# A change to a kernel

A Trainium2 kernel in raw Bass. Each change is traced through the code before it is run; then its result is given, and at the end why.

## The inputs

From the reference program:

~~~python
kernel_name = 'mk_prb_d2_jaxref_r4_8b3d3a'
~~~

The reference program's inputs, by name, type and shape:

~~~text
L0_attn_x: float32 [8, 1024, 256]
L0_attn_Wq: float32 [256, 256]
L0_attn_Wk: float32 [256, 256]
L0_attn_Wv: float32 [256, 256]
L0_attn_Wo: float32 [256, 256]
L0_ffn_W_gate: float32 [256, 8]
L0_ffn_b_gate: float32 [8]
L0_ffn_W1: float32 [8, 256, 256]
L0_ffn_b1: float32 [8, 256]
L0_ffn_W2: float32 [8, 256, 256]
L0_ffn_b2: float32 [8, 256]
L1_attn_Wq: float32 [256, 256]
L1_attn_Wk: float32 [256, 256]
L1_attn_Wv: float32 [256, 256]
L1_attn_Wo: float32 [256, 256]
L1_attn_bo: float32 [256]
L1_ffn_We: float32 [8, 256, 256]
L1_ffn_be: float32 [8, 256]
L1_ffn_Wg: float32 [256, 8]
L1_ffn_bg: float32 [8]
~~~

## The kernel

This version passes the check below. Parts that the changes do not touch are left out, as marked.

~~~python
from contextlib import ExitStack
import concourse.bass as bass
from concourse import mybir
F32 = mybir.dt.float32
BF16 = mybir.dt.bfloat16
ALU = mybir.AluOpType
ACT = mybir.ActivationFunctionType
AX_X = mybir.AxisListType.X
P = 128
BANK = 512
NB, T, D = 8, 1024, 256
H, DH = 16, 16
E = 8
GR = 16
EPS = 1e-5
TINY = 1e-12
LOWEST = -3.0e38
LAYERS = 2
NT = T // P
KD = D // P
GH = 4
NG = H // GH
HS = 32
VW = DH + 1
VROW = H * VW + HS - VW
CH = T // BANK
STACK = 6 * DH
Q_PARTS = (0, 0, 0, 1, 1, 2)
K_PARTS = (0, 1, 2, 0, 1, 0)
MROWS = 2
SROWS = STACK + MROWS
HT = NT // CH
NSETS = CH * NG
UNITS = [(n, k) for n in range(NSETS) for k in range((n // NG + 1) * HT)]
NU = len(UNITS)
FIRST = [next(u for u in range(NU) if UNITS[u][0] == n) for n in range(NSETS)]
LAST = [max(u for u in range(NU) if UNITS[u][0] == n) for n in range(NSETS)]
DRAIN = 4
def pieces_of(n):
    c = n % NSETS // NG
    return [(j, t, a, min(a + BANK, (t + 1) * P)) for a in range(0, (c + 1) * BANK, BANK)
            for j in range(GH) for t in range(c * HT, (c + 1) * HT)]
NPIECES = ([4] * 8 + [0] * 2 + [6, 6, 6, 7, 7] + [5] * 6 + [2] + [5] * 4 + [4] * 3 + [4] * 8 + [0]
           + [4] * 4 + [0] + [4] * 4 + [0])
STREAM = [(n, k) for n in range(2, NSETS + 2) for k in range(len(pieces_of(n)))]
assert len(NPIECES) == NU and sum(NPIECES) == len(STREAM)
TURNS = {}
for n in range(2, NSETS + 2):
    end = 1 + sum(1 for m, _ in STREAM if m <= n)
    TURNS[next(s for s in range(NU) if sum(NPIECES[:s + 1]) >= end - 1) + 1] = n
QUANTA = CH * E * KD
LAG = 3
NHALVES = 2 * QUANTA + LAG
CHUNK_HALVES = QUANTA + LAG
X_FULL = 25
def spread(first, last, count, light):
    n = [1 if s in light else 0 for s in range(first, last + 1)]
    rest, free = count - sum(n), [k for k, a in enumerate(n) if a == 0]
    for m, k in enumerate(free):
        n[k] = (m + 1) * rest // len(free) - m * rest // len(free)
    return n
HALVES = ([0] * 3 + spread(3, X_FULL, CHUNK_HALVES, (3, 4, 5, 6, 7, 8, 9))
          + spread(X_FULL + 1, NU - 1, NHALVES - CHUNK_HALVES, (30, 31, 32, 33, 45)))
assert len(HALVES) == NU and sum(HALVES) == NHALVES and max(HALVES) <= 2
OT0, Y0 = LAST[NG - 1] + 3, X_FULL + 2
LN0, XT0, PROJ0, V0 = Y0 + 1, Y0 + 2, (30, 31, 32, 33), (45, 45, 46, 47)
GATES, GATE_ROWS = (0, 12), (1, 13)
LN1, XT1, PROJ1, V1 = 4, 5, (6, 6, 7, 7), (8, 9, 10, 11)
OT1, Y1 = LAST[NSETS - 1] + 3, LAST[NSETS - 1] + 4
WB_FIRST = (3, 18)
NP = 2 * KD
def now(l, s):
    return [(0, NU + s), (1, s)] if l == 1 and s < DRAIN else [(l, s)]
def unit(l, s):
    return s if l >= 0 and 0 <= s < NU else None
def bundle(l, s):
    if not 0 <= s < NU:
        return []
    a = sum(NPIECES[:s])
    return [(n, k) for n, k in STREAM[a:a + NPIECES[s]] if l >= 0 or n >= NSETS]
def turned(l, s):
    n = TURNS.get(s)
    return n if n is not None and (l >= 0 or n >= NSETS) else None
def halves(l, s):
    a = sum(HALVES[:s])
    return list(range(a, a + HALVES[s])) if l >= 0 and 0 <= s < NU else []
def begun(l, s):
    return [p // 2 for p in halves(l, s) if p % 2 == 1 and p < 2 * QUANTA]
def experts_done(l, s):
    for p in halves(l, s):
        if (p - LAG + 1) % QUANTA == 0 and p >= LAG:
            return (p - LAG) // QUANTA
    return None
def ends_set(s):
    return LAST.index(s) if s in LAST else None
def projections(l, s):
    return ([(1, n, l) for n, at_step in enumerate(PROJ1) if at_step == s and l >= 0]
            + [(0, n, l + 1) for n, at_step in enumerate(PROJ0) if at_step == s])
# ... lines 99 to 106 left out
def is_diag(u):
    n, k = UNITS[u]
    return k >= n // NG * HT
DIAG_NO = {u: n for n, u in enumerate(u for u in range(NU) if is_diag(u))}
NDIAG = len(DIAG_NO)
BEFORE = [(-1, s) for s in range(LN0, NU)]
BODY = [(l, s) for l in range(LAYERS) for s in range(NU + (DRAIN if l == LAYERS - 1 else 0))]
def uses():
    mx, st, begin = {}, {}, {}
    for part in (BEFORE, BODY):
        for l, s in part:
            if s == 0:
                begin[l] = (len(mx), len(st))
            for n, k in bundle(l, s):
                mx[l, "max", n, k] = len(mx)
            if unit(l, s) is not None:
                for j in range(GH):
                    st[l, "unit", s, j] = len(st)
            for r, d in now(l, s):
                if turned(r, d) is not None:
                    mx[r, "turn", turned(r, d)] = len(mx)
                if r >= 0 and ends_set(d - 2) is not None:
                    mx[r, "out", ends_set(d - 2)] = len(mx)
                for c, at_step in enumerate((OT0, OT1)):
# ... lines 131 to 148 left out
MX, ST, BEGIN = uses()
LOOP_MX, LOOP_ST = BEGIN[0]
NMX, NST = len(MX) - LOOP_MX, len(ST) - LOOP_ST
assert LOOP_MX % 2 == LOOP_ST % 2 == NMX % 2 == NST % 2 == 0
NY = 2 * CH
def attention_moe_kernel(nc, A, out):
    ctx = ExitStack()
    with ctx:
        def sb(name, shape, dt=F32):
            return ctx.enter_context(nc.sbuf_tensor(name, shape, dt))
        def sem(name):
            return ctx.enter_context(nc.semaphore(name))
# ... lines 161 to 164 left out
        bg = [sb(f"bg{l}", [P, E]) for l in range(LAYERS)]
# ... lines 166 to 172 left out
        parts = sb("parts", [P, KD, 2, 3, BANK], BF16)
        rest = sb("rest", [P, 2, BANK])
# ... lines 175 to 201 left out
        mT = sb("mT", [MROWS * GH * HT, P], BF16)
        graw = sb("graw", [P, NT, E])
        gs = sb("gs", [P, NT, E])
        gtot = sb("gtot", [P, NT])
        ginv = sb("ginv", [P, NT])
        rank = graw
        gate = sb("gate", [P, NT, GR])
        cgt = sb("cgt", [P, HT, E, E])
        cge = sb("cge", [P, HT, E, E])
        earlier = sb("earlier", [P, E, E])
        qk_dram = nc.dram_tensor("qk_parts", (CH, KD, 2, 3, P, BANK), BF16, kind="Internal").ap()
        gate_dram = nc.dram_tensor("gate_rows", (CH, E, BANK), F32, kind="Internal").ap()
        def bank(name):
            return ctx.enter_context(nc.psum_tensor(name, [P, BANK], F32))
# ... lines 216 to 219 left out
        py = [bank(f"py{n}") for n in range(2)]
        w_attn = [sem(f"w_attn{l}") for l in range(LAYERS)]
# ... lines 222 to 227 left out
        mx_full = sem("mx_full")
        mx_read = sem("mx_read")
        st_full = sem("st_full")
        st_read = sem("st_read")
        parts_ready = sem("parts_ready")
# ... lines 233 to 236 left out
        logits_ready = sem("logits_ready")
        gexp_ready = sem("gexp_ready")
        gate_ready = sem("gate_ready")
# ... lines 240 to 242 left out
        mrow_loaded = sem("mrow_loaded")
# ... lines 244 to 249 left out
        hs_used = sem("hs_used")
        y_read = sem("y_read")
        hi_ready = sem("hi_ready")
        mid_ready = sem("mid_ready")
# ... lines 254 to 258 left out
        def at(i, l, per_round, n):
            return i * (LAYERS * per_round) + (l * per_round + n)
        def apart(eng):
            eng.sem_inc(waits_passed, 1)
        def mx_no(i, *key):
            return i * NMX + MX[key]
        def st_no(i, *key):
            return i * NST + ST[key]
        def mx_done(i, *key):
            return mx_no(i, *key) + 3
        def st_done(i, *key):
            return st_no(i, *key) + 3
        def own_chain(eng, s, per_iter):
            count, before = [0], [0]
            def link(i, ins):
                count[0] += 1
                ins.then_inc(s, 1)
                eng.wait_ge(s, i * per_iter + (before[0] + count[0]))
                apart(eng)
            def enter_loop():
                before[0], count[0] = count[0], 0
            def leave_loop():
                assert count[0] == per_iter, (count, per_iter)
# ... lines 282 to 284 left out
            def load(dst, src, s):
                sp.dma_start(dst, src).then_inc(s, 16)
# ... lines 287 to 394 left out
        def _(pool):
# ... lines 396 to 418 left out
            pool.memset(mrest[:], 0.0).then_inc(consts, 1)
            def deviations(i, l, c):
                ts = slice(c * HT, (c + 1) * HT)
                pool.wait_ge(stat_ready, at(i, l, CH, c + 1))
                apart(pool)
                link(i, pool.tensor_scalar(rstd[:, ts], mv[:, ts, 1], EPS, None, ALU.add))
                pool.tensor_tensor(rstd[:, ts], rstd[:, ts], half[:, 0:HT], ALU.pow).then_inc(rstd_ready, 1)
            def split_maxima(i, l, n):
                pool.wait_ge(mx_read, mx_done(i, l, "max", n, len(pieces_of(n)) - 1))
                apart(pool)
                m = GH * HT
                link(i, pool.tensor_scalar(mrest[:], rmax[:, n % 2], -1.0, None, ALU.mult))
                link(i, pool.tensor_copy(mparts[:, 0:m], mrest[:]))
                link(i, pool.tensor_tensor(mrest[:], mrest[:], mparts[:, 0:m], ALU.subtract))
                pool.tensor_copy(mparts[:, m:2 * m], mrest[:]).then_inc(msplit_ready, 1)
            def spread_gates(i, l, n):
                c = n // E
                if n % E == 0:
                    pool.wait_ge(gate_stored[c], at(i, l, 16, 16))
                    apart(pool)
                last = 2 * (n - 4) + 2 if n >= 4 else 0
                pool.wait_ge(hs_ready, at(i, l, QUANTA, 2 + last))
                apart(pool)
                pool.dma_start(wb[:, n % 4], gate_dram[c, n % E].partition_broadcast(P)
                               ).then_inc(wb_loaded[n % 4], 16)
            def gate_rows(i, l, q):
                c, e, k = q // (E * KD), q // KD % E, q % KD
                n = c * E + e
                pool.wait_ge(wb_loaded[n % 4], at(i, l, 64, 16 * (n // 4 + 1)))
                pool.wait_ge(hs_used, at(i, l, QUANTA, q + 1))
                if l == 0:
                    pool.wait_ge(h_read, i * QUANTA + (q + 2))
                    src = hid[:, q % 2]
                else:
                    src = xnT[:, k, c * BANK:(c + 1) * BANK]
                pool.tensor_tensor(hs[:, (l * QUANTA + q) % 3], src, wb[:, n % 4], ALU.mult).then_inc(hs_ready, 1)
            spread_at = {}
            for l in range(LAYERS):
                for n in range(CH * E):
                    free = 0
                    if n >= 4:
                        free = next(s for s in range(NU) if 2 * (n - 4) + 1 in begun(l, s))
                    spread_at.setdefault((l, max(free, WB_FIRST[n // E])), []).append(n)
            def step(i, l, s):
                for r, d in now(l, s):
                    if turned(r, d) is not None:
                        split_maxima(i, r, turned(r, d))
                for q in begun(l, s):
                    gate_rows(i, l, q)
                for c, n, r in projections(l, s - 1):
                    pool.wait_ge(mid_ready, at(i, r, CH * NP, c * NP + n + 1))
                    pool.tensor_tensor(parts[:, n // 2, n % 2, 2], rest[:, n % 2], parts[:, n // 2, n % 2, 1],
                                       ALU.subtract).then_inc(parts_ready, 1)
                if unit(l, s) is not None and is_diag(s):
                    pool.wait_ge(st_read, st_done(i, l, "unit", s, GH - 1))
                    apart(pool)
                    tri = probs[:, s % 2, :, 0:P]
                    pool.affine_select(out=tri, in_=tri, compare_op=ALU.is_ge, fill=0.0, base=0,
                                       pattern=[[0, GH], [1, P]], channel_multiplier=-1).then_inc(masked, 1)
                if s == LN1 and l >= 0:
                    deviations(i, l, 1)
                if s == LN0:
                    deviations(i, l + 1, 0)
                for n in spread_at.get((l, s), []):
                    spread_gates(i, l, n)
            for l, s in BEFORE:
# ... lines 485 to 491 left out
        def _(act):
            act.wait_ge(consts, 1)
            for col, (s, n) in enumerate(((st_read, 2), (h_read, 1), (o_read, 1))):
                act.activation(graw[:, 0, col:col + 1], half[:, 0:1], ACT.Exp).then_inc(s, n)
            load = lambda dst, src, s: act.dma_start(dst, src).then_inc(s, 16)
            for dst, src in ((w1, A["w1"]), (w2, A["w2"])):
                load(dst[:], src.rearrange("e (k p) n -> p e k n", p=P), w_moe[0])
# ... lines 499 to 505 left out
            load(we[:], A["we"].rearrange("e (k p) n -> p e k n", p=P), w_moe[1])
            def full(i, *key):
                act.wait_ge(st_full, st_no(i, *key) + 1)
                return pst[ST[key] % 2]
            def exponentials(i, l, s, j):
                w = unit_cols(s)[1]
                if j == 0:
                    act.wait_ge(probs_used, at(i, l, NU, s + 1))
                ps = full(i, l, "unit", s, j)
                act.activation(probs[:, s % 2, j, 0:w], ps[:, 0:w], ACT.Exp, scale=DH ** -0.5).then_inc(st_read, 1)
            def hidden(i, l, p):
                if l == 0 and p % 2 == 1 and p < 2 * QUANTA:
                    q = p // 2
                    act.wait_ge(h_full, i * QUANTA + (q + 1))
                    act.wait_ge(hs_ready, at(i, 0, QUANTA, q + 1))
                    act.wait_ge(w_moe[0], 48)
                    act.activation(hid[:, q % 2], ph[:], ACT.Relu,
                                   bias=b1[:, q // KD % E, q % KD:q % KD + 1]).then_inc(h_read, 1)
            def step(i, l, s):
                ps = halves(l, s)
                if unit(l, s) is not None:
                    exponentials(i, l, s, 0)
                for p in ps[:1]:
                    hidden(i, l, p)
                if unit(l, s) is not None:
                    exponentials(i, l, s, 1)
                for p in ps[1:]:
                    hidden(i, l, p)
                for r, d in now(l, s):
                    n = ends_set(d - 1)
                    if r >= 0 and n is not None:
                        act.wait_ge(probs_used, at(i, r, NU, 2 + d))
                        act.activation(oraw[:], po[:], ACT.Copy).then_inc(o_read, 1)
                if l == 1 and s in GATES:
                    c = GATES.index(s)
                    act.wait_ge(logits_ready, i * CH + (c + 1))
                    act.activation(graw[:, c * HT:(c + 1) * HT], gs[:, c * HT:(c + 1) * HT],
                                   ACT.Exp).then_inc(gexp_ready, 1)
                for c, n, r in projections(l, s - 1):
                    act.wait_ge(mx_read, mx_done(i, l, "proj", c, n))
                    act.activation(parts[:, n // 2, n % 2, 1], rest[:, n % 2], ACT.Copy).then_inc(mid_ready, 1)
                if unit(l, s) is not None:
                    exponentials(i, l, s, 2)
                    exponentials(i, l, s, 3)
                for r, d in now(l, s):
                    for c, at_step in enumerate((OT0, OT1)):
                        if r >= 0 and d == at_step:
                            if (r, c) in ((0, 0), (1, 1)):
                                act.wait_ge(stored[1 - c], i * 16 + (1 + 16 * c))
                            for k in range(KD):
                                ps = full(i, r, "oT", c, k)
                                act.activation(attn[:, k], ps[:], ACT.Copy).then_inc(st_read, 1)
                    for c, at_step in enumerate((XT0, XT1)):
                        if d == at_step and (r >= 0 or c == 0):
                            for k in range(KD):
                                ps = full(i, r, "xT", c, k)
                                act.activation(xnT[:, k, c * BANK:(c + 1) * BANK], ps[:],
                                               ACT.Copy).then_inc(st_read, 1)
                    for c, n, r1 in projections(r, d):
                        if (r, c) != (-1, 0):
                            act.wait_ge(qk_stored[n // 2], at(i, r1, CH * 32, c * 32))
                        act.wait_ge(mx_full, mx_no(i, r, "proj", c, n) + 1)
                        act.activation(parts[:, n // 2, n % 2, 0], pmx[MX[r, "proj", c, n] % 2][:],
                                       ACT.Copy).then_inc(hi_ready, 1)
                    for t, _ in value_tiles(r, d):
                        ps = full(i, r, "v", t)
                        dst = v[:, t, 0:H * VW].rearrange("p (h d) -> p h d", d=VW)[:, :, 0:DH]
                        act.activation(dst, ps[:, 0:D].rearrange("p (h d) -> p h d", d=DH), ACT.Copy)
                        act.activation(graw[:, t], ps[:, D:D + E], ACT.Copy).then_inc(st_read, 1)
            for l, s in BEFORE:
                step(0, l, s)
# ... lines 577 to 580 left out
        def _(dve):
# ... lines 582 to 584 left out
            link, enter_loop, leave_loop = own_chain(dve, dve_done, LAYERS * (CH + 5 * CH + 2 * NSETS) + 7 * CH)
            def full(i, *key):
                dve.wait_ge(mx_full, mx_no(i, *key) + 1)
                return pmx[MX[key] % 2]
            def statistics(i, c):
                for t in range(c * HT, (c + 1) * HT):
                    ins = dve.bn_stats(stats[:, t], x[:, t])
                link(i, ins)
                for t in range(c * HT, (c + 1) * HT):
                    ins = dve.bn_aggr(mv[:, t], stats[:, t])
                ins.then_inc(stat_ready, 1)
            def normalise(i, l, c):
                dve.wait_ge(rstd_ready, at(i, l, CH, c + 1))
                for t in range(c * HT, (c + 1) * HT):
                    dve.tensor_scalar(xn[:, t - c * HT], x[:, t], mv[:, t, 0:1], rstd[:, t:t + 1], ALU.subtract,
                                      ALU.mult).then_inc(xn_ready, 1)
            def maximum(i, l, n, k):
                j, t, a, b = pieces_of(n)[k]
                col = j * HT + t % HT
                if k == 0 and (l, n) not in ((-1, NSETS), (-1, NSETS + 1)):
                    dve.wait_ge(msplit_ready, at(i, l, NSETS, n - 1))
                    apart(dve)
                src = full(i, l, "max", n, k)[:, 0:b - a]
                if b < (t + 1) * P:
                    dve.tensor_reduce(rmax0[:, col:col + 1], src, AX_X, ALU.max).then_inc(mx_read, 1)
                else:
                    apart(dve)
                    if a:
                        dve.wait_ge(mx_read, mx_done(i, l, "max", n, k - GH * HT))
                        apart(dve)
                    dve.tensor_tensor_reduce(
                        out=src, in0=src, in1=mask[:, BANK - (b - a):BANK], op0=ALU.add,
                        op1=ALU.max, scale=1.0, scalar=rmax0[:, col:col + 1] if a else LOWEST,
                        accum_out=rmax[:, n % 2, col:col + 1]).then_inc(mx_read, 1)
            def begin_gates(i, l, c):
                ts = slice(c * HT, (c + 1) * HT)
                if c == 0:
                    dve.wait_ge(st_read, i * NST + (BEGIN[l][1] + 2))
                else:
                    dve.wait_ge(st_read, st_done(i, l, "v", NT - 1))
                dve.wait_ge(w_attn[l], 96)
                link(i, dve.tensor_tensor(gs[:, ts], graw[:, ts], bg[l][:].unsqueeze(1).broadcast_to([P, HT, E]),
                                          ALU.add))
                if l == 1:
                    link(i, dve.tensor_reduce(gtot[:, ts], gs[:, ts], AX_X, ALU.max))
                    dve.tensor_tensor(gs[:, ts], gs[:, ts], gtot[:, ts].unsqueeze(2).broadcast_to([P, HT, E]),
                                      ALU.subtract).then_inc(logits_ready, 1)
            def end_gates(i, l, c):
                ts = slice(c * HT, (c + 1) * HT)
                tile_e = lambda a: a[:, ts].unsqueeze(2).broadcast_to([P, HT, E])
                value, picked = gs[:, ts], gate[:, ts, 0:E]
                if l == 1:
                    dve.wait_ge(gexp_ready, i * CH + (c + 1))
                    link(i, dve.tensor_reduce(gtot[:, ts], graw[:, ts], AX_X, ALU.add))
                    link(i, dve.reciprocal(ginv[:, ts], gtot[:, ts]))
                    link(i, dve.tensor_tensor(value, graw[:, ts], tile_e(ginv), ALU.mult))
                other = value.unsqueeze(2).broadcast_to([P, HT, E, E])
                own = value.unsqueeze(3).broadcast_to([P, HT, E, E])
                dve.tensor_tensor(cgt[:], other, own, ALU.is_gt)
                link(i, dve.tensor_tensor(cge[:], other, own, ALU.is_ge))
                link(i, dve.tensor_tensor(cge[:], cge[:], earlier[:].unsqueeze(1).broadcast_to([P, HT, E, E]),
                                          ALU.mult))
                link(i, dve.tensor_tensor(cgt[:], cgt[:], cge[:], ALU.max))
                link(i, dve.tensor_reduce(rank[:, ts], cgt[:], AX_X, ALU.add))
                pick = dve.scalar_tensor_tensor(out=picked, in0=rank[:, ts], scalar=1.5, in1=value,
                                                op0=ALU.is_lt, op1=ALU.mult)
                if l == 1:
                    link(i, pick)
                    link(i, dve.tensor_reduce(gtot[:, ts], picked, AX_X, ALU.add))
                    link(i, dve.reciprocal(ginv[:, ts], gtot[:, ts]))
                    pick = dve.tensor_tensor(picked, picked, tile_e(ginv), ALU.mult)
                pick.then_inc(gate_ready, 1)
            def attention_output(i, l, n):
                g, c = n % NG, n // NG
                if n == NG:
                    dve.wait_ge(st_full, st_no(i, l, "oT", 0, KD - 1) + 1)
                src = full(i, l, "out", n)[:].rearrange("p (t h d) -> p t h d", h=GH, d=HS)
                total = osum[:, n % 2]
                link(i, dve.tensor_scalar(total, src[:, :, :, DH], TINY, None, ALU.max))
                link(i, dve.reciprocal(total, total))
                dst = otok[:, :, g * GH * DH:(g + 1) * GH * DH]
                dve.tensor_tensor(dst.rearrange("p t (h d) -> p t h d", d=DH), src[:, :, :, 0:DH],
                                  total.unsqueeze(3).broadcast_to([P, HT, GH, DH]),
                                  ALU.mult).then_inc(mx_read, 1)
            def add_attention(i, l, c):
                if l == LAYERS - 1:
                    dve.wait_ge(mx_full, mx_no(i, l, "y", 2 * c + 1) + 1)
                for b in range(2 * c, 2 * c + 2):
                    ps = full(i, l, "y", b)
                    rows = slice(2 * b, 2 * b + 2)
                    dst = x[:, rows] if l == 0 else result[:, 2 * b - c * HT:2 * b - c * HT + 2]
                    dve.tensor_tensor(dst.rearrange("p t d -> p (t d)"), ps[:],
                                      x[:, rows].rearrange("p t d -> p (t d)"), ALU.add).then_inc(mx_read, 1)
            def add_experts(i, l, c):
                dve.wait_ge(hs_used, at(i, l, QUANTA, 3 + (c + 1) * E * KD))
                for b in range(2):
                    t = c * HT + b * 2
                    dve.tensor_tensor(x[:, t:t + 2].rearrange("p t d -> p (t d)"), py[b][:],
                                      x[:, t:t + 2].rearrange("p t d -> p (t d)"), ALU.add).then_inc(y_read, 1)
            def step(i, l, s):
                if s == XT0:
                    normalise(i, l + 1, 0)
                if s == XT1 and l >= 0:
                    normalise(i, l, 1)
                if l >= 0 and s in GATES:
                    begin_gates(i, l, GATES.index(s))
                for n, k in bundle(l, s):
                    maximum(i, l, n, k)
                if experts_done(l, s) is not None:
                    add_experts(i, l, experts_done(l, s))
                for r, d in now(l, s):
                    n = turned(r, d)
                    if n is not None:
                        ps = full(i, r, "turn", n)
                        if (r, n) != (-1, NSETS):
                            dve.wait_ge(mrow_loaded, at(i, r, NSETS * 32, 32 * n))
                        dve.tensor_copy(mT[:], ps[:].bitcast(BF16)[0:MROWS * GH * HT, 0:P]).then_inc(mx_read, 1)
                    if r >= 0 and ends_set(d - 2) is not None:
                        attention_output(i, r, ends_set(d - 2))
                    for c, at_step in enumerate((Y0, Y1)):
                        if r >= 0 and d == at_step:
                            add_attention(i, r, c)
                    if r >= 0 and d in GATE_ROWS:
                        c = GATE_ROWS.index(d)
                        ps = full(i, r, "gateT", c)
                        dve.tensor_copy(gateT[0:GR, c * BANK:(c + 1) * BANK], ps[0:GR, :]).then_inc(mx_read, 1)
                    for c, n, r1 in projections(r, d):
                        p = c * NP + n
                        dve.wait_ge(hi_ready, at(i, r1, CH * NP, p + 1))
                        dve.wait_ge(parts_ready, at(i, r1, CH * NP, p + 1))
                        dve.tensor_tensor(rest[:, n % 2], pmx[MX[r, "proj", c, n] % 2][:],
                                          parts[:, n // 2, n % 2, 0], ALU.subtract).then_inc(mx_read, 1)
                if s == LN0:
                    if l == 0:
                        dve.wait_ge(mx_read, mx_done(i, l, "y", 1))
                    else:
                        dve.wait_ge(x_loaded[0], i * 16 + (16 if l < 0 else 32))
                    apart(dve)
                    statistics(i, 0)
                if s == LN1 and l >= 0:
                    if l == 0:
                        dve.wait_ge(x_loaded[1], i * 16 + 16)
                    else:
                        dve.wait_ge(mx_read, mx_done(i, 0, "y", 3))
                    apart(dve)
                    statistics(i, 1)
                if l >= 0 and s in GATES:
                    end_gates(i, l, GATES.index(s))
            for l, s in BEFORE:
                step(0, l, s)
            enter_loop()
# ... lines 736 to 740 left out
        def _(pe):
            pe.wait_ge(consts, 1)
            for b, (s, n) in enumerate(((probs_used, 2), (hs_used, 3))):
                pe.transpose(py[b][:, 0:P], ident[:], ident[:]).then_inc(s, n)
            def mx(i, *key):
                pe.wait_ge(mx_read, mx_no(i, *key) + 1)
                return pmx[MX[key] % 2]
            def st(i, *key):
                pe.wait_ge(st_read, st_no(i, *key) + 1)
                return pst[ST[key] % 2]
            def scores(i, l, s, j):
                if unit(l, s) is None:
                    return
                n, k = UNITS[s]
                a, w = unit_cols(s)
                a %= BANK
                if j == 0 and k == 0:
                    pe.wait_ge(mrow_loaded, at(i, l, NSETS * 32, 32 * (n + 1)))
                ps = st(i, l, "unit", s, j)
                keys = k_first[:, n % NG] if k < HT else k_second[:, n % 2]
                pe.matmul(ps[:, 0:w], keys[0:SROWS, j, k % HT * P:(k % HT + 1) * P],
                          qs[0:SROWS, n % NG, j, a:a + w], start=True, stop=True).then_inc(st_full, 1)
            def maxima(i, l, s, m):
                ps = bundle(l, s)
                if m >= len(ps):
                    return
                n, k = ps[m]
                j, t, a, b = pieces_of(n)[k]
                if k == 0:
                    pe.wait_ge(q_loaded[n % NG], at(i, l, 2 * 96, (n // NG + 1) * 96))
                    if n % NSETS < NG:
                        pe.wait_ge(k_first_loaded[n % NG], at(i, l, 96, (n // NSETS + 1) * 96))
                if k == GH * HT:
                    pe.wait_ge(k_second_loaded[n % 2], at(i, l, 2 * 96, (n % NG // 2 + 1) * 96))
                bk = mx(i, l, "max", n, k)
                keys = k_first[:, n % NG] if a == 0 else k_second[:, n % 2]
                pe.matmul(bk[:, 0:b - a], qs[0:STACK, n % NG, j, t % HT * P:(t % HT + 1) * P],
                          keys[0:STACK, j, 0:b - a], start=True, stop=True).then_inc(mx_full, 1)
            def hidden(i, l, p):
                if l == 0 and p < 2 * QUANTA:
                    q, k = p // 2, p % 2
                    c, e, m = q // (E * KD), q // KD % E, q % KD
                    if k == 0:
                        pe.wait_ge(w_moe[0], 48)
                        pe.wait_ge(h_read, i * QUANTA + (q + 1))
                    mm = pe.matmul(ph[:], w1[:, e, k, m * P:(m + 1) * P],
                                   xnT[:, k, c * BANK:(c + 1) * BANK], start=(k == 0), stop=(k == KD - 1))
                    if k == KD - 1:
                        mm.then_inc(h_full, 1)
            def expert_out(i, l, p, m):
                if p < LAG:
                    return
                q, t = (p - LAG) // 2, (p - LAG) % 2 * 2 + m
                e, k = q // KD % E, q % KD
                c = q // (E * KD)
                first, last = q % (E * KD) == 0, q % (E * KD) == E * KD - 1
                if t == 0:
                    pe.wait_ge(w_moe[l], 48 if l == 0 else 16)
                    pe.wait_ge(hs_ready, at(i, l, QUANTA, 2 + q + 1))
                if first and t % 2 == 0:
                    pe.wait_ge(y_read, at(i, l, NY, 2 * c + t // 2 + 1))
                mm = pe.matmul(py[t // 2][:, t % 2 * D:(t % 2 + 1) * D],
                               hs[:, (l * QUANTA + q) % 3, t * P:(t + 1) * P], (w2 if l == 0 else we)[:, e, k],
                               start=first and t % 2 == 0, stop=last, skip_group_check=True)
                if t == HT - 1:
                    mm.then_inc(hs_used, 1)
# ... lines 807 to 829 left out
            def turn_maxima(i, l, n):
                pe.wait_ge(msplit_ready, at(i, l, NSETS, n + 1))
                bk = mx(i, l, "turn", n)
                apart(pe)
                pe.transpose(bk[:].bitcast(BF16)[0:MROWS * GH * HT, 0:P], mparts[:], identb[:]).then_inc(mx_full, 1)
            def turn_set(i, l, n):
                pe.wait_ge(o_read, at(i, l, NSETS, 1 + n + 1))
                bk = mx(i, l, "out", n)
                for t in range(HT):
                    mm = pe.transpose(bk[:, t * P:(t + 1) * P], oraw[:, t * P:(t + 1) * P], ident[:])
                mm.then_inc(mx_full, 1)
            def turn_output(i, l, c):
                pe.wait_ge(mx_read, mx_done(i, l, "out", (c + 1) * NG - 1))
                for k in range(KD):
                    turn(i, st(i, l, "oT", c, k), otok, k)
            def project_output(i, l, c):
                pe.wait_ge(st_read, st_done(i, l, "oT", c, KD - 1))
                for b in range(2 * c, 2 * c + 2):
                    ps = mx(i, l, "y", b)
# ... lines 849 to 857 left out
            def turn_gates(i, l, c):
                pe.wait_ge(gate_ready, at(i, l, CH, c + 1))
                ps = mx(i, l, "gateT", c)
                for t in range(HT):
                    mm = pe.transpose(ps[0:GR, t * P:(t + 1) * P], gate[:, HT * c + t], ident[:])
                mm.then_inc(mx_full, 1)
            def project(i, l, c, n, r):
                pe.wait_ge(w_attn[r % LAYERS], 96)
                pe.wait_ge(st_read, st_done(i, l, "xT", c, KD - 1))
                ps = mx(i, l, "proj", c, n)
                tile, q = n // 2, n % 2
# ... lines 869 to 878 left out
            def step(i, l, s):
                one, two = halves(l, s)[:1], halves(l, s)[1:]
                maxima(i, l, s, 0)
                for p in one:
                    hidden(i, l, p)
                maxima(i, l, s, 1)
                scores(i, l, s, 0)
                for p in two:
                    hidden(i, l, p)
                maxima(i, l, s, 2)
                attend(i, l, s)
                maxima(i, l, s, 3)
                scores(i, l, s, 1)
                for p in one:
                    expert_out(i, l, p, 0)
                maxima(i, l, s, 4)
                scores(i, l, s, 2)
                for p in one:
                    expert_out(i, l, p, 1)
                maxima(i, l, s, 5)
                for p in two:
                    expert_out(i, l, p, 0)
                scores(i, l, s, 3)
                for p in two:
                    expert_out(i, l, p, 1)
                maxima(i, l, s, 6)
                for r, d in now(l, s):
                    if turned(r, d) is not None:
                        turn_maxima(i, r, turned(r, d))
                    if r >= 0 and ends_set(d - 2) is not None:
                        turn_set(i, r, ends_set(d - 2))
                    for c, at_step in enumerate((OT0, OT1)):
                        if r >= 0 and d == at_step:
                            turn_output(i, r, c)
                    for c, at_step in enumerate((Y0, Y1)):
                        if r >= 0 and d == at_step:
                            project_output(i, r, c)
                    if r >= 0 and d in GATE_ROWS:
                        turn_gates(i, r, GATE_ROWS.index(d))
                    for c, at_step in enumerate((XT0, XT1)):
                        if d == at_step and (r >= 0 or c == 0):
                            pe.wait_ge(xn_ready, at(i, r + 1 - c, NT, (c + 1) * HT))
                            for k in range(KD):
                                turn(i, st(i, r, "xT", c, k), xn, k)
                    for c, n, r1 in projections(r, d):
                        project(i, r, c, n, r1)
                    for t, r1 in value_tiles(r, d):
                        values(i, r, t, r1)
# ... lines 927 to 931 left out
def kernel(**inputs):
# ... lines 933 to 955 left out
    def declare(name, a):
        a = np.ascontiguousarray(a)
        arrays[f"in_{name}"] = a
        return nc.dram_tensor(f"in_{name}", a.shape, mybir.dt.from_np(a.dtype), kind="ExternalInput").ap()
# ... lines 960 to 963 left out
    out = nc.dram_tensor("out_0", (NB, T, D), F32, kind="ExternalOutput").ap()
# ... lines 965 to 968 left out
~~~

## The check

Each version is built for the chip and then run in the instruction-level simulator with its race detector on. The run must end, and the outputs must be finite and agree with the reference within bounds. A version can fail by a data race, a semaphore race, a deadlock, NaN or inf, wrong values, a read of memory that it has not written, or a refusal by the build. The simulator fills memory that was never written with NaN and refuses most reads of bytes that still belong to an earlier tile.

## Change 1, to the kernel above

~~~diff
--- before.py
+++ after.py
@@ -44,6 +44,7 @@
            + [4] * 4 + [0] + [4] * 4 + [0])
 STREAM = [(n, k) for n in range(2, NSETS + 2) for k in range(len(pieces_of(n)))]
 assert len(NPIECES) == NU and sum(NPIECES) == len(STREAM)
+BEFORE_TURN = 3
 TURNS = {}
 for n in range(2, NSETS + 2):
     end = 1 + sum(1 for m, _ in STREAM if m <= n)
@@ -60,11 +61,12 @@
         n[k] = (m + 1) * rest // len(free) - m * rest // len(free)
     return n
 HALVES = ([0] * 3 + spread(3, X_FULL, CHUNK_HALVES, (3, 4, 5, 6, 7, 8, 9))
-          + spread(X_FULL + 1, NU - 1, NHALVES - CHUNK_HALVES, (30, 31, 32, 33, 45)))
-assert len(HALVES) == NU and sum(HALVES) == NHALVES and max(HALVES) <= 2
+          + spread(X_FULL + 1, NU + 2, NHALVES - CHUNK_HALVES, (30, 31, 32, 33, 45)))
+assert len(HALVES) == NU + 3 and sum(HALVES) == NHALVES and max(HALVES) <= 2
 OT0, Y0 = LAST[NG - 1] + 3, X_FULL + 2
 LN0, XT0, PROJ0, V0 = Y0 + 1, Y0 + 2, (30, 31, 32, 33), (45, 45, 46, 47)
-GATES, GATE_ROWS = (0, 12), (1, 13)
+GATES, GATE_ROWS = (0, 12), (2, 14)
+GATE_PARTS, GATE_PACE = 13, 2
 LN1, XT1, PROJ1, V1 = 4, 5, (6, 6, 7, 7), (8, 9, 10, 11)
 OT1, Y1 = LAST[NSETS - 1] + 3, LAST[NSETS - 1] + 4
 WB_FIRST = (3, 18)
@@ -82,15 +84,12 @@
     n = TURNS.get(s)
     return n if n is not None and (l >= 0 or n >= NSETS) else None
 def halves(l, s):
-    a = sum(HALVES[:s])
-    return list(range(a, a + HALVES[s])) if l >= 0 and 0 <= s < NU else []
+    return [(r, sum(HALVES[:d]) + m) for r, d in now(l, s) if r >= 0 and 0 <= d < len(HALVES)
+            for m in range(HALVES[d])]
 def begun(l, s):
-    return [p // 2 for p in halves(l, s) if p % 2 == 1 and p < 2 * QUANTA]
+    return [(r, p // 2) for r, p in halves(l, s) if p % 2 == 1 and p < 2 * QUANTA]
 def experts_done(l, s):
-    for p in halves(l, s):
-        if (p - LAG + 1) % QUANTA == 0 and p >= LAG:
-            return (p - LAG) // QUANTA
-    return None
+    return [(r, (p - LAG) // QUANTA) for r, p in halves(l, s) if p >= LAG and (p - LAG + 1) % QUANTA == 0]
 def ends_set(s):
     return LAST.index(s) if s in LAST else None
 def projections(l, s):
@@ -117,14 +116,16 @@
         for l, s in part:
             if s == 0:
                 begin[l] = (len(mx), len(st))
-            for n, k in bundle(l, s):
+            for n, k in bundle(l, s)[:BEFORE_TURN]:
+                mx[l, "max", n, k] = len(mx)
+            if turned(l, s) is not None:
+                mx[l, "turn", turned(l, s)] = len(mx)
+            for n, k in bundle(l, s)[BEFORE_TURN:]:
                 mx[l, "max", n, k] = len(mx)
             if unit(l, s) is not None:
                 for j in range(GH):
                     st[l, "unit", s, j] = len(st)
             for r, d in now(l, s):
-                if turned(r, d) is not None:
-                    mx[r, "turn", turned(r, d)] = len(mx)
                 if r >= 0 and ends_set(d - 2) is not None:
                     mx[r, "out", ends_set(d - 2)] = len(mx)
                 for c, at_step in enumerate((OT0, OT1)):
@@ -457,28 +458,27 @@
                 for n in range(CH * E):
                     free = 0
                     if n >= 4:
-                        free = next(s for s in range(NU) if 2 * (n - 4) + 1 in begun(l, s))
+                        free = next(s for s in range(NU) if (l, 2 * (n - 4) + 1) in begun(l, s))
                     spread_at.setdefault((l, max(free, WB_FIRST[n // E])), []).append(n)
             def step(i, l, s):
-                for r, d in now(l, s):
-                    if turned(r, d) is not None:
-                        split_maxima(i, r, turned(r, d))
-                for q in begun(l, s):
-                    gate_rows(i, l, q)
-                for c, n, r in projections(l, s - 1):
-                    pool.wait_ge(mid_ready, at(i, r, CH * NP, c * NP + n + 1))
-                    pool.tensor_tensor(parts[:, n // 2, n % 2, 2], rest[:, n % 2], parts[:, n // 2, n % 2, 1],
-                                       ALU.subtract).then_inc(parts_ready, 1)
+                if turned(l, s) is not None:
+                    split_maxima(i, l, turned(l, s))
+                if s == XT1 and l >= 0:
+                    deviations(i, l, 1)
+                if s == XT0:
+                    deviations(i, l + 1, 0)
+                for r, q in begun(l, s):
+                    gate_rows(i, r, q)
                 if unit(l, s) is not None and is_diag(s):
                     pool.wait_ge(st_read, st_done(i, l, "unit", s, GH - 1))
                     apart(pool)
                     tri = probs[:, s % 2, :, 0:P]
                     pool.affine_select(out=tri, in_=tri, compare_op=ALU.is_ge, fill=0.0, base=0,
                                        pattern=[[0, GH], [1, P]], channel_multiplier=-1).then_inc(masked, 1)
-                if s == LN1 and l >= 0:
-                    deviations(i, l, 1)
-                if s == LN0:
-                    deviations(i, l + 1, 0)
+                for c, n, r in projections(l, s - 1):
+                    pool.wait_ge(mid_ready, at(i, r, CH * NP, c * NP + n + 1))
+                    pool.tensor_tensor(parts[:, n // 2, n % 2, 2], rest[:, n % 2], parts[:, n // 2, n % 2, 1],
+                                       ALU.subtract).then_inc(parts_ready, 1)
                 for n in spread_at.get((l, s), []):
                     spread_gates(i, l, n)
             for l, s in BEFORE:
@@ -522,31 +522,32 @@
                     act.activation(hid[:, q % 2], ph[:], ACT.Relu,
                                    bias=b1[:, q // KD % E, q % KD:q % KD + 1]).then_inc(h_read, 1)
             def step(i, l, s):
-                ps = halves(l, s)
+                work = halves(l, s)
+                for r, p in work[:1]:
+                    hidden(i, r, p)
                 if unit(l, s) is not None:
                     exponentials(i, l, s, 0)
-                for p in ps[:1]:
-                    hidden(i, l, p)
-                if unit(l, s) is not None:
-                    exponentials(i, l, s, 1)
-                for p in ps[1:]:
-                    hidden(i, l, p)
+                if l == 1 and s in GATES:
+                    c = GATES.index(s)
+                    act.wait_ge(logits_ready, i * CH + (c + 1))
+                    act.activation(graw[:, c * HT:(c + 1) * HT], gs[:, c * HT:(c + 1) * HT],
+                                   ACT.Exp).then_inc(gexp_ready, 1)
                 for r, d in now(l, s):
                     n = ends_set(d - 1)
                     if r >= 0 and n is not None:
                         act.wait_ge(probs_used, at(i, r, NU, 2 + d))
                         act.activation(oraw[:], po[:], ACT.Copy).then_inc(o_read, 1)
-                if l == 1 and s in GATES:
-                    c = GATES.index(s)
-                    act.wait_ge(logits_ready, i * CH + (c + 1))
-                    act.activation(graw[:, c * HT:(c + 1) * HT], gs[:, c * HT:(c + 1) * HT],
-                                   ACT.Exp).then_inc(gexp_ready, 1)
+                if unit(l, s) is not None:
+                    exponentials(i, l, s, 1)
+                for r, p in work[1:]:
+                    hidden(i, r, p)
+                if unit(l, s) is not None:
+                    exponentials(i, l, s, 2)
+                if unit(l, s) is not None:
+                    exponentials(i, l, s, 3)
                 for c, n, r in projections(l, s - 1):
                     act.wait_ge(mx_read, mx_done(i, l, "proj", c, n))
                     act.activation(parts[:, n // 2, n % 2, 1], rest[:, n % 2], ACT.Copy).then_inc(mid_ready, 1)
-                if unit(l, s) is not None:
-                    exponentials(i, l, s, 2)
-                    exponentials(i, l, s, 3)
                 for r, d in now(l, s):
                     for c, at_step in enumerate((OT0, OT1)):
                         if r >= 0 and d == at_step:
@@ -616,44 +617,53 @@
                         out=src, in0=src, in1=mask[:, BANK - (b - a):BANK], op0=ALU.add,
                         op1=ALU.max, scale=1.0, scalar=rmax0[:, col:col + 1] if a else LOWEST,
                         accum_out=rmax[:, n % 2, col:col + 1]).then_inc(mx_read, 1)
-            def begin_gates(i, l, c):
-                ts = slice(c * HT, (c + 1) * HT)
-                if c == 0:
-                    dve.wait_ge(st_read, i * NST + (BEGIN[l][1] + 2))
-                else:
-                    dve.wait_ge(st_read, st_done(i, l, "v", NT - 1))
-                dve.wait_ge(w_attn[l], 96)
-                link(i, dve.tensor_tensor(gs[:, ts], graw[:, ts], bg[l][:].unsqueeze(1).broadcast_to([P, HT, E]),
-                                          ALU.add))
-                if l == 1:
-                    link(i, dve.tensor_reduce(gtot[:, ts], gs[:, ts], AX_X, ALU.max))
-                    dve.tensor_tensor(gs[:, ts], gs[:, ts], gtot[:, ts].unsqueeze(2).broadcast_to([P, HT, E]),
-                                      ALU.subtract).then_inc(logits_ready, 1)
-            def end_gates(i, l, c):
+            def gates(i, l, c, part):
                 ts = slice(c * HT, (c + 1) * HT)
                 tile_e = lambda a: a[:, ts].unsqueeze(2).broadcast_to([P, HT, E])
                 value, picked = gs[:, ts], gate[:, ts, 0:E]
-                if l == 1:
+                other = value.unsqueeze(2).broadcast_to([P, HT, E, E])
+                own = value.unsqueeze(3).broadcast_to([P, HT, E, E])
+                if part == 0:
+                    if c == 0:
+                        dve.wait_ge(st_read, i * NST + (BEGIN[l][1] + 2))
+                    else:
+                        dve.wait_ge(st_read, st_done(i, l, "v", NT - 1))
+                    dve.wait_ge(w_attn[l], 96)
+                    link(i, dve.tensor_tensor(value, graw[:, ts], bg[l][:].unsqueeze(1).broadcast_to([P, HT, E]),
+                                              ALU.add))
+                elif part == 1 and l == 1:
+                    link(i, dve.tensor_reduce(gtot[:, ts], value, AX_X, ALU.max))
+                elif part == 2 and l == 1:
+                    dve.tensor_tensor(value, value, tile_e(gtot), ALU.subtract).then_inc(logits_ready, 1)
+                elif part == 3 and l == 1:
                     dve.wait_ge(gexp_ready, i * CH + (c + 1))
                     link(i, dve.tensor_reduce(gtot[:, ts], graw[:, ts], AX_X, ALU.add))
+                elif part == 4 and l == 1:
                     link(i, dve.reciprocal(ginv[:, ts], gtot[:, ts]))
+                elif part == 5 and l == 1:
                     link(i, dve.tensor_tensor(value, graw[:, ts], tile_e(ginv), ALU.mult))
-                other = value.unsqueeze(2).broadcast_to([P, HT, E, E])
-                own = value.unsqueeze(3).broadcast_to([P, HT, E, E])
-                dve.tensor_tensor(cgt[:], other, own, ALU.is_gt)
-                link(i, dve.tensor_tensor(cge[:], other, own, ALU.is_ge))
-                link(i, dve.tensor_tensor(cge[:], cge[:], earlier[:].unsqueeze(1).broadcast_to([P, HT, E, E]),
-                                          ALU.mult))
-                link(i, dve.tensor_tensor(cgt[:], cgt[:], cge[:], ALU.max))
-                link(i, dve.tensor_reduce(rank[:, ts], cgt[:], AX_X, ALU.add))
-                pick = dve.scalar_tensor_tensor(out=picked, in0=rank[:, ts], scalar=1.5, in1=value,
-                                                op0=ALU.is_lt, op1=ALU.mult)
-                if l == 1:
-                    link(i, pick)
-                    link(i, dve.tensor_reduce(gtot[:, ts], picked, AX_X, ALU.add))
+                elif part == 6:
+                    dve.tensor_tensor(cgt[:], other, own, ALU.is_gt)
+                elif part == 7:
+                    link(i, dve.tensor_tensor(cge[:], other, own, ALU.is_ge))
+                elif part == 8:
+                    link(i, dve.tensor_tensor(cge[:], cge[:], earlier[:].unsqueeze(1).broadcast_to([P, HT, E, E]),
+                                              ALU.mult))
+                elif part == 9:
+                    link(i, dve.tensor_tensor(cgt[:], cgt[:], cge[:], ALU.max))
+                elif part == 10:
+                    link(i, dve.tensor_reduce(rank[:, ts], cgt[:], AX_X, ALU.add))
+                elif part == 11:
+                    pick = dve.scalar_tensor_tensor(out=picked, in0=rank[:, ts], scalar=1.5, in1=value,
+                                                    op0=ALU.is_lt, op1=ALU.mult)
+                    if l == 1:
+                        link(i, pick)
+                        link(i, dve.tensor_reduce(gtot[:, ts], picked, AX_X, ALU.add))
+                    else:
+                        pick.then_inc(gate_ready, 1)
+                elif part == 12 and l == 1:
                     link(i, dve.reciprocal(ginv[:, ts], gtot[:, ts]))
-                    pick = dve.tensor_tensor(picked, picked, tile_e(ginv), ALU.mult)
-                pick.then_inc(gate_ready, 1)
+                    dve.tensor_tensor(picked, picked, tile_e(ginv), ALU.mult).then_inc(gate_ready, 1)
             def attention_output(i, l, n):
                 g, c = n % NG, n // NG
                 if n == NG:
@@ -681,24 +691,30 @@
                     t = c * HT + b * 2
                     dve.tensor_tensor(x[:, t:t + 2].rearrange("p t d -> p (t d)"), py[b][:],
                                       x[:, t:t + 2].rearrange("p t d -> p (t d)"), ALU.add).then_inc(y_read, 1)
+            def turn_maxima(i, l, n):
+                ps = full(i, l, "turn", n)
+                if (l, n) != (-1, NSETS):
+                    dve.wait_ge(mrow_loaded, at(i, l, NSETS * 32, 32 * n))
+                dve.tensor_copy(mT[:], ps[:].bitcast(BF16)[0:MROWS * GH * HT, 0:P]).then_inc(mx_read, 1)
             def step(i, l, s):
-                if s == XT0:
-                    normalise(i, l + 1, 0)
-                if s == XT1 and l >= 0:
-                    normalise(i, l, 1)
-                if l >= 0 and s in GATES:
-                    begin_gates(i, l, GATES.index(s))
-                for n, k in bundle(l, s):
-                    maximum(i, l, n, k)
-                if experts_done(l, s) is not None:
-                    add_experts(i, l, experts_done(l, s))
+                work = bundle(l, s)
+                for m in range(max(len(work), 2 * BEFORE_TURN - 2)):
+                    if m == BEFORE_TURN and turned(l, s) is not None:
+                        turn_maxima(i, l, turned(l, s))
+                    for n, k in work[m:m + 1]:
+                        maximum(i, l, n, k)
+                    if m == 1 and s == XT0:
+                        normalise(i, l + 1, 0)
+                    if m == 1 and s == XT1 and l >= 0:
+                        normalise(i, l, 1)
+                    for c, first in enumerate(GATES):
+                        part = ((s - first) * 4 + m) * GATE_PACE
+                        if l >= 0 and s >= first and m < 4:
+                            for n in range(part, min(part + GATE_PACE, GATE_PARTS)):
+                                gates(i, l, c, n)
+                for r, c in experts_done(l, s):
+                    add_experts(i, r, c)
                 for r, d in now(l, s):
-                    n = turned(r, d)
-                    if n is not None:
-                        ps = full(i, r, "turn", n)
-                        if (r, n) != (-1, NSETS):
-                            dve.wait_ge(mrow_loaded, at(i, r, NSETS * 32, 32 * n))
-                        dve.tensor_copy(mT[:], ps[:].bitcast(BF16)[0:MROWS * GH * HT, 0:P]).then_inc(mx_read, 1)
                     if r >= 0 and ends_set(d - 2) is not None:
                         attention_output(i, r, ends_set(d - 2))
                     for c, at_step in enumerate((Y0, Y1)):
@@ -728,8 +744,6 @@
                         dve.wait_ge(mx_read, mx_done(i, 0, "y", 3))
                     apart(dve)
                     statistics(i, 1)
-                if l >= 0 and s in GATES:
-                    end_gates(i, l, GATES.index(s))
             for l, s in BEFORE:
                 step(0, l, s)
             enter_loop()
@@ -879,32 +893,38 @@
             def step(i, l, s):
                 one, two = halves(l, s)[:1], halves(l, s)[1:]
                 maxima(i, l, s, 0)
-                for p in one:
-                    hidden(i, l, p)
+                for r, p in one:
+                    hidden(i, r, p)
+                    if r == 1:
+                        expert_out(i, r, p, 0)
                 maxima(i, l, s, 1)
                 scores(i, l, s, 0)
-                for p in two:
-                    hidden(i, l, p)
                 maxima(i, l, s, 2)
                 attend(i, l, s)
+                if turned(l, s) is not None:
+                    turn_maxima(i, l, turned(l, s))
                 maxima(i, l, s, 3)
                 scores(i, l, s, 1)
-                for p in one:
-                    expert_out(i, l, p, 0)
+                for r, p in two:
+                    hidden(i, r, p)
+                    if r == 1:
+                        expert_out(i, r, p, 0)
                 maxima(i, l, s, 4)
+                for r, p in one:
+                    if r == 0:
+                        expert_out(i, r, p, 0)
                 scores(i, l, s, 2)
-                for p in one:
-                    expert_out(i, l, p, 1)
+                for r, p in one:
+                    expert_out(i, r, p, 1)
                 maxima(i, l, s, 5)
-                for p in two:
-                    expert_out(i, l, p, 0)
+                for r, p in two:
+                    if r == 0:
+                        expert_out(i, r, p, 0)
                 scores(i, l, s, 3)
-                for p in two:
-                    expert_out(i, l, p, 1)
+                for r, p in two:
+                    expert_out(i, r, p, 1)
                 maxima(i, l, s, 6)
                 for r, d in now(l, s):
-                    if turned(r, d) is not None:
-                        turn_maxima(i, r, turned(r, d))
                     if r >= 0 and ends_set(d - 2) is not None:
                         turn_set(i, r, ends_set(d - 2))
                     for c, at_step in enumerate((OT0, OT1)):
~~~

### Trace

1. The diff in order.
   - `BEFORE_TURN = 3` is added.
   - `HALVES` grows to NU+3 entries, so the second chunk's expert work runs into the drain steps.
   - `GATE_ROWS` becomes (2, 14); `GATE_PARTS`, `GATE_PACE` are added.
   - `halves`, `begun` and `experts_done` return (layer, index) pairs through `now`.
   - `uses()` puts "turn" after three maxima in the `pmx` order.
   - Pool: `deviations` moves to XT0/XT1, the `parts` subtract goes later, `gate_rows` takes r.
   - ACT: `hidden` goes first; the gate Exp and the `oraw` copy move before `exponentials 1`; the `mid_ready` copy goes last.
   - DVE: the gates are cut into 13 parts, two per maximum slot; `normalise` moves after m = 1; the turn moves to m = 3.
   - PE: `hidden`, `expert_out` and `turn_maxima` are reordered.

2. Constants. NSETS = 8, NU = 16 + 32 = 48, LAST = 3, 7, 11, 15, 23, 31, 39, 47. OT0 = 18, Y0 = 27, LN0 = 28, XT0 = 29, OT1 = 50, Y1 = 51. QUANTA = 32, NHALVES = 67, CHUNK_HALVES = 35. The second `spread` covers steps 26 to 50: 25 steps, 5 of them light, leaving 27 over 20 free steps. Step 50 is m = 19 and gets 27 − 25 = 2 halves, p = 65 and 66. Layer 0's steps 48 to 50 run as (1,0) to (1,2), where layer 1's `HALVES[0..2]` are 0, so layers do not mix and the maximum of 2 holds.

3. Does the turn order agree everywhere? `uses()` has bundle[:3], turn, bundle[3:]. PE has maxima 0, 1, 2, `turn_maxima`, maxima 3 onward. DVE loops at least 4 times and turns at m == 3 before that maximum. TURNS' greatest key is 47 (the total is reached at step 46), so dropping `now` loses no turn. These agree.

4. Gate parts. Two per slot and four slots per step: parts 0–7 in the first step, 8–12 in the next, finished before GATE_ROWS at 2 and 14. Links for layer 0 are parts 0, 7, 8, 9, 10: five. Layer 1 adds 1, 3, 4, 5, two in 11 and 12: seven. That fits `5*CH` per layer plus `7*CH`. `is_gt` in part 6 is unlinked, but the link on part 7 follows it before part 9 reads `cgt`. Part 3 waits `gexp_ready`, which follows ACT's read of part 2's `gs`. Closed.

5. Can the gates deadlock? At m = 1 DVE waits `gexp_ready`; ACT's Exp needs `exponentials 0`, hence PE `scores 0`, which sits after maxima 1. Maxima 0 and 1 are both read by DVE before part 3. ACT's first `hidden` needs PE's first `hidden`, placed after maxima 0. The second `hidden` on ACT follows `exponentials 1`, and PE issues it after `scores 1`. The `oraw` wait depends on `attend`, whose body is left out; PE issues it after maxima 2 and before `scores 1`. No cycle shows.

6. PE order for r == 1: (p1,0), (p2,0), (p1,1), (p2,1). With p1 even this gives t2 of q, t0 of q+1, t3 of q. Could t0 of a new chunk wait on `y_read`, which needs t3 of the old chunk? The chunk ends at p = 34, and exactly 35 halves lie through step 25, so p = 35 starts step 26. The boundary never falls inside a step. In each py bank the starting t0 or t2 still precedes t1 or t3. Closed.

7. Pool and the extended layer 0. `spread_gates` for layer 1 n = 0 is at step 3 and waits `hs_ready` 32 + 2, so all layer-0 quanta have been multiplied before wb[0..3] are refilled. `deviations` at XT0/XT1 follow statistics issued one step earlier. These hold.

8. The moved `add_experts`. It writes `x[:, t:t + 2]` and signals only `y_read`. For c = 1, p = 66 puts it at d = 50, one step before `add_attention` at Y1 = 51, which reads the same x[:, 4:8] on the same engine. What wait stands between them?
   - Layer 0: the reader runs at (1,3), the writer at (1,2). Four maxima precede y2 at (1,3), so y2's bank was waited for at use y2 − 2, a maximum that DVE read after `add_experts`. `full` of y2 therefore carries the order back to DVE. Closed for layer 0.
   - Layer 1: at s = 50, `bundle` is empty and the gate parts are past 13. DVE issues only the two adds of `add_experts(i, 1, 1)`, with `.then_inc(y_read, 1)`. At s = 51 it waits `mx_full` for "y" 3, then y2, and reads `x[:, rows]`.

9. What does `mx_full` of y3 imply in layer 1? `mx` waits `mx_read >= no + 1`, while `mx_done` is no + 3: it asks for use no − 2 to be read. After step 47 the mx uses are "out" of set 7 (step 49), then y2, y3; oT goes to `pst`. So y3 − 2 is out 7, read by `attention_output` at step 49. Before the change `add_experts` was done by step 47, ahead of that read and of its links, so the extra wait `if l == LAYERS - 1` covered it. Now `add_experts` comes at step 50, after out 7.

10. Does another path close it? PE `turn_output` waits `mx_done` of out 7; `project_output` waits `st_read` of oT; ACT's oT copies wait `stored[0]`, chunk 0's store. None of the printed waits includes `y_read`; its printed consumer is `expert_out`, for a later chunk. The tail of `project_output` is left out and untouched. DVE has no link between the steps. The Trainium skill's VectorE page states that DVE's drain does not make a same-engine read-after-write safe without a semaphore, and this kernel links such pairs elsewhere. The read of x[:, 4:6] follows its write with one instruction between; that of x[:, 6:8] has one between too. Nothing orders completion before the read.

11. Weighing. The counts, bank order and gate cycle close. The unordered read-after-write on `x[:, 4:8]` in layer 1's drain occurs in every batch and on every schedule, since no wait lies between. The values may still come out right, but the race detector should report it first. The forecast is a data race on `x` between `add_experts` and `add_attention`.

Verdict before the run: it fails with a data race (chance of passing: 12 in 100).

### Result

The version failed with a data race.

~~~text
RaceCondition: Single-core race (core 0)
READ(x) without proper synchronization with prior op WRITE(x) which is DVE instruction #913, but this READ is only synchronized with DVE instructions through #912.
Prior Instruction I-7653 : DVE TensorTensor wait:S[hs_used]>=R[DVE_tmp_7650] out=[dt.float32@x_set+1024:[[2048, 128], [1, 512]]] in=[dt.float32@py0_set:[[512, 128], [1, 512]], dt.float32@x_set+1024:[[2048, 128], [1, 512]]] op=AluOpType.add  update:S[y_read]++1
Current Instruction I-7661 : DVE TensorTensor wait:S[mx_full]>=R[DVE_tmp_7658] out=[dt.float32@turned_out_set:[[1024, 128], [1, 512]]] in=[dt.float32@pmx0_set:[[512, 128], [1, 512]], dt.float32@x_set+1024:[[2048, 128], [1, 512]]] op=AluOpType.add  update:S[mx_read]++1
~~~

## Trying a fix

Steps 8 to 10 found it: WRITE(x), instruction #913 waiting on `hs_used`, is `add_experts`' first add; the READ waiting on `mx_full` is `add_attention`'s. The synchronization stops at #912. A repair can make `add_attention` wait until `y_read` counts both adds of its chunk.

~~~diff
--- before.py
+++ after.py
@@ -679,4 +679,6 @@
             def add_attention(i, l, c):
                 if l == LAYERS - 1:
+                    dve.wait_ge(y_read, at(i, l, NY, 2 * c + 4))
+                    apart(dve)
                     dve.wait_ge(mx_full, mx_no(i, l, "y", 2 * c + 1) + 1)
                 for b in range(2 * c, 2 * c + 2):
~~~

The two adds of chunk c bring `y_read` to `2 * c + 4` within the layer, if it likely starts at 2, as the first waits of `expert_out` for 1 and 2 suggest. Both adds are issued earlier on the same engine, so no cycle arises; `apart` follows the kernel's other waits on its own semaphores. A wrong start count would deadlock or race, and a fault in the next batch may still be hidden. Chance of passing: 85 in 100.

The patched version passed the check.

The run confirms that the race on `x` is gone and nothing new is reported; the patched version was not run on a chip. The wait cures the fault by counting the adds themselves. It gives up no part of the change; at layer 1's first chunk it should already be met. The start of 2 was a guess at left-out lines, and the pass fits it. Layer 0 still rests on step 8's chain.

## Why change 1 failed

The deciding rule, that a VectorE read of what an earlier VectorE instruction wrote needs a wait or an explicit drain that proves the write complete, comes from the message and the Trainium skill's VectorE page. In the original kernel the last half ran by step 47, so the read of "out" 7 at step 49 and its links came after the write and covered it.

That page also measured that one intervening DVE op removes the stale read, and one stands between here, so harm on a chip is unclear (not run).

The trace in hindsight. The forecast was right. Steps 8 to 10 decided it: layer 1's `add_experts` at step 50, y3 − 2 being out 7, and no printed wait on `y_read` in the reader's path.

Step 11 is false in "no wait lies between": the waits on `mx_full` for y3 and y2 lie between, but they cover DVE only through #912. Step 1 is loose on ACT: only the first half's `hidden` goes first, and the loop over `now` still follows the `mid_ready` copy.

Step 10 leaves out that the VectorE page says one intervening op removes the stale read. It also rested on the left-out tail of `project_output`, and step 5 on the left-out `attend`. The patched version's pass settles, for the simulator, the doubts of steps 4 to 7.

To carry over. When a change moves a write later on one engine, recheck which later wait proves it complete: a semaphore chain with a lag of two uses may reach back only to an instruction before the write.
